# A change to a kernel

A Trainium2 kernel in raw Bass. Each change is traced through the code before it is run; then its result is given, and at the end why.

## The inputs

From the reference program:

~~~python
kernel_name = 'mk_macaron_d1_jaxref_r4_77d11f'
_drawn_inputs = setup_inputs
def setup_inputs(seed: int=0):
    np.random.seed(seed)
    _w = jnp.asarray
    def _L0_attn_setup():
        import jax, jax.numpy as jnp
        import numpy as np
        D_MODEL = 512
        N_HEAD = 16
        HEAD_DIM = D_MODEL // N_HEAD
        SCALE = 1.0 / HEAD_DIM ** 0.5
        key = jax.random.key(seed)
        kx, kq, kk, kv, ko = jax.random.split(key, 5)
        std = 1.0 / np.sqrt(D_MODEL)
        return {'x': jax.random.normal(kx, (2, 512, D_MODEL), dtype=jnp.float32), 'w_q': jax.random.normal(kq, (D_MODEL, D_MODEL), dtype=jnp.float32) * std, 'w_k': jax.random.normal(kk, (D_MODEL, D_MODEL), dtype=jnp.float32) * std, 'w_v': jax.random.normal(kv, (D_MODEL, D_MODEL), dtype=jnp.float32) * std, 'w_o': jax.random.normal(ko, (D_MODEL, D_MODEL), dtype=jnp.float32) * std}
    _L0_attn_in = _L0_attn_setup()
    def _L0_ffn_setup():
        import jax, jax.numpy as jnp
        import numpy as np
        @jax.custom_vjp
        def ste_sign(x):
            return jnp.sign(x)
        def _ste_fwd(x):
            return (jnp.sign(x), None)
        def _ste_bwd(_, g):
            return (g,)
        ste_sign.defvjp(_ste_fwd, _ste_bwd)
        D_MODEL = 512
        D_HIDDEN = 2048
        key = jax.random.key(seed)
        k_x, k_up, k_dn = jax.random.split(key, 3)
        x = jax.random.normal(k_x, (2, 512, D_MODEL), dtype=jnp.float32)
        up_weight = jax.random.normal(k_up, (D_HIDDEN, D_MODEL), dtype=jnp.float32) * 0.02
        down_weight = jax.random.normal(k_dn, (D_MODEL, D_HIDDEN), dtype=jnp.float32) * 0.02
        up_scale = jnp.ones((D_HIDDEN,), dtype=jnp.float32)
        down_scale = jnp.ones((D_MODEL,), dtype=jnp.float32)
        output_scale = jnp.ones((1,), dtype=jnp.float32)
        return {'x': x, 'up_weight': up_weight, 'down_weight': down_weight, 'up_scale': up_scale, 'down_scale': down_scale, 'output_scale': output_scale}
    _L0_ffn_in = _L0_ffn_setup()
    _d = {'L0_attn_x': _L0_attn_in['x'], 'L0_attn_w_q': _L0_attn_in['w_q'], 'L0_attn_w_k': _L0_attn_in['w_k'], 'L0_attn_w_v': _L0_attn_in['w_v'], 'L0_attn_w_o': _L0_attn_in['w_o'], 'L0_ffn_up_weight': _L0_ffn_in['up_weight'], 'L0_ffn_down_weight': _L0_ffn_in['down_weight'], 'L0_ffn_up_scale': _L0_ffn_in['up_scale'], 'L0_ffn_down_scale': _L0_ffn_in['down_scale'], 'L0_ffn_output_scale': _L0_ffn_in['output_scale']}
    _x0 = _d['L0_attn_x']
    _d['L0_attn_x'] = jax.random.normal(jax.random.fold_in(jax.random.key(seed), 1), (2, 2048, 512), dtype=_x0.dtype)
    del _x0
    return _d
def setup_inputs(seed=0):
    import zlib
    import numpy as np
    out = dict(_drawn_inputs(seed))
    spreads = {'L0_ffn_up_scale': (1.0, 0.2), 'L0_ffn_down_scale': (1.0, 0.2)}
    factors = {'L0_attn_w_q': 8.0, 'L0_attn_w_k': 8.0, 'L0_attn_w_v': 8.0, 'L0_attn_w_o': 8.0}
    for name, (base, spread) in spreads.items():
        noise = np.random.default_rng([zlib.crc32(name.encode()), seed]).standard_normal(out[name].shape)
        drawn = base * np.exp(spread * noise) if base else spread * noise
        out[name] = jnp.asarray(drawn.astype(out[name].dtype))
    for name, factor in factors.items():
        out[name] = (out[name] * factor).astype(out[name].dtype)
    return out
~~~

## The kernel

This version passes the check below. Parts that the changes do not touch are left out, as marked.

~~~python
import concourse.bass as bass
from concourse import mybir
from contextlib import ExitStack
F32 = mybir.dt.float32
F32R = mybir.dt.float32r
ALU = mybir.AluOpType
ACT = mybir.ActivationFunctionType
AX = mybir.AxisListType
P = 128
BATCH, SEQ, D, HID = 2, 2048, 512, 2048
TOK = BATCH * SEQ
HEADS, HD = 16, 32
SCALE = 1.0 / HD ** 0.5
EPS = 1e-5
CH = 512
NCH = TOK // CH
DT = D // P
HT = HID // P
KT = SEQ // P
QC = SEQ // CH
NH = BATCH * HEADS
# ... lines 22 to 26 left out
HALF = (slice(0, DT // 2), slice(DT // 2, DT))
class Norm:
    def __init__(self, nc, ctx, tag, ones_mean):
        def sb(n, shape, dt=F32):
            return ctx.enter_context(nc.sbuf_tensor(f"{tag}_{n}", shape, dt))
        self.nc, self.ones = nc, ones_mean
        self.pair = sb("pair", [P, 2, CH])
        self.sum = sb("sum", [P, CH])
        self.sum_hi, self.sum_lo = sb("sum_hi", [P, CH], F32R), sb("sum_lo", [P, CH], F32R)
        self.var, self.std = sb("var", [P, CH]), sb("std", [P, CH])
        self.inv, self.tmp = sb("inv", [P, CH]), sb("tmp", [P, CH])
        self.cent = sb("cent", [P, DT, CH])
        self.work = sb("work", [P, DT, CH])
        self.mean_ps = ctx.enter_context(nc.psum_tensor(f"{tag}_mean", [P, CH], F32))
        self.var_ps = ctx.enter_context(nc.psum_tensor(f"{tag}_varps", [P, CH], F32))
# ... lines 42 to 44 left out
    def vector(self, dve, k, m, x, lo, hi):
# ... lines 46 to 48 left out
        if k == 0:
            ins = nc.vector.tensor_tensor(self.pair[:], x[:, 0:2, :], x[:, 2:4, :], ALU.add)
        elif k == 1:
            ins = nc.vector.tensor_tensor(self.sum[:], self.pair[:, 0, :], self.pair[:, 1, :], ALU.add)
        elif k == 2:
            ins = nc.vector.tensor_copy(self.sum_hi[:], self.sum[:])
        elif k == 3:
            ins = nc.vector.tensor_tensor(self.sum_lo[:], self.sum[:], f32(self.sum_hi[:]), ALU.subtract)
        elif k == 4:
            dve.wait_ge(self.pe, m * 2 + 1)
            mean = self.mean_ps[:].unsqueeze(1).to_broadcast([P, DT, CH])
            ins = nc.vector.tensor_tensor(self.cent[:], x, mean, ALU.subtract)
        elif k == 5:
            dve.wait_ge(self.act, m * NA + 1)
            ins = nc.vector.tensor_tensor(self.pair[:], self.work[:, 0:2, :], self.work[:, 2:4, :], ALU.add)
        elif k == 6:
            ins = nc.vector.tensor_tensor(self.sum[:], self.pair[:, 0, :], self.pair[:, 1, :], ALU.add)
        elif k == 7:
            ins = nc.vector.tensor_copy(self.sum_hi[:], self.sum[:])
        elif k == 8:
            ins = nc.vector.tensor_tensor(self.sum_lo[:], self.sum[:], f32(self.sum_hi[:]), ALU.subtract)
        elif k == 9:
            dve.wait_ge(self.pe, m * 2 + 2)
            ins = nc.vector.tensor_scalar(self.var[:], self.var_ps[:], EPS, None, ALU.add)
        elif k == 10:
            dve.wait_ge(self.act, m * NA + 2)
            ins = nc.vector.reciprocal(self.inv[:], self.std[:])
        elif k == 11:
            ins = nc.vector.scalar_tensor_tensor(self.tmp[:], self.var[:], -0.5, self.inv[:], ALU.mult, ALU.mult)
        elif k == 12:
            ins = nc.vector.tensor_tensor(self.tmp[:], self.tmp[:], self.inv[:], ALU.mult)
        elif k == 13:
            ins = nc.vector.scalar_tensor_tensor(self.inv[:], self.tmp[:], 1.5, self.inv[:], ALU.add, ALU.mult)
        elif k in (14, 15):
            h = HALF[k - 14]
            inv = self.inv[:].unsqueeze(1).to_broadcast([P, DT // 2, CH])
            ins = nc.vector.tensor_tensor(self.work[:, h, :], self.cent[:, h, :], inv, ALU.mult)
        else:
            h = HALF[k - 16]
            dve.wait_ge(self.act, m * NA + k - 13)
            ins = nc.vector.tensor_tensor(lo[:, h, :], self.work[:, h, :], f32(hi[:, h, :]), ALU.subtract)
        ins.then_inc(self.dve, 1)
    def scalar(self, act, k, m, hi):
        nc = self.nc
        act.wait_ge(self.dve, m * NV + (5, 10, 15, 16)[k])
        if k == 0:
            ins = nc.scalar.activation(self.work[:], self.cent[:], ACT.Square)
        elif k == 1:
            ins = nc.scalar.activation(self.std[:], self.var[:], ACT.Sqrt)
        else:
            h = HALF[k - 2]
            ins = nc.scalar.activation(hi[:, h, :], self.work[:, h, :], ACT.Copy)
        ins.then_inc(self.act, 1)
# ... lines 102 to 107 left out
class Stream:
    def __init__(self, nc, ctx, tag, ones_mean):
        def sb(n, dt=F32):
            return ctx.enter_context(nc.sbuf_tensor(f"{tag}_{n}", [P, DT, CH], dt))
        self.x = [sb(f"x{i}") for i in range(2)]
        self.out = sb("out")
        self.hi = [sb(f"hi{i}", F32R) for i in range(2)]
        self.lo = [sb(f"lo{i}", F32R) for i in range(2)]
# ... lines 116 to 124 left out
class Signs:
    def __init__(self, nc, ctx, tag, up_raw, down_raw, stages):
        self.nc, self.up_raw, self.down_raw, self.stages = nc, up_raw, down_raw, stages
        self.up = ctx.enter_context(nc.sbuf_tensor(f"{tag}_up_w", [P, DT, HID], F32R))
        self.down = ctx.enter_context(nc.sbuf_tensor(f"{tag}_down_w", [P, HT, D], F32R))
# ... lines 130 to 140 left out
        dst = self.up[:, q, :] if q < 4 else self.down[:, 4 * (q - 4):4 * (q - 3), :].rearrange("p a b -> p (a b)")
        self.nc.scalar.activation(dst, self.stage(q), ACT.Sign).then_inc(self.made, 1)
class HeadOut:
    def __init__(self, nc, ctx, att, sums_scr, inv_all):
        def sb(n, shape):
            return ctx.enter_context(nc.sbuf_tensor(f"head_{n}", shape, F32))
        self.nc, self.att, self.sums_scr, self.inv_all = nc, att, sums_scr, inv_all
        self.raw, self.total = sb("raw", [P, CH]), sb("total", [P, CH])
        self.tot_t, self.inv_t = sb("tot_t", [P, KT]), sb("inv_t", [P, KT])
        self.out_copied = ctx.enter_context(nc.semaphore("head_out_copied"))
        self.sums_copied = ctx.enter_context(nc.semaphore("head_sums_copied"))
        self.out_stored = ctx.enter_context(nc.semaphore("head_out_stored"))
        self.sums_moved = ctx.enter_context(nc.semaphore("head_sums_moved"))
        self.inv_stored = ctx.enter_context(nc.semaphore("head_inv_stored"))
        self.divided = ctx.enter_context(nc.semaphore("head_divided"))
    def copy_out(self, act, H, o_ps):
        if not isinstance(H, int) or H > 0:
            act.wait_ge(self.out_stored, 16 * QC * H)
        self.nc.scalar.activation(self.raw[:], o_ps[:], ACT.Copy).then_inc(self.out_copied, 1)
# ... lines 160 to 166 stand in the diff
            eng.dma_start(self.att[bass.ds(row, HD), bass.ds(col + c * CH, CH)], self.raw[c * HD:(c + 1) * HD, :]).then_inc(self.out_stored, 16)
    def move_sums(self, eng, H, head, col):
        eng.wait_ge(self.sums_copied, H + 1)
        eng.dma_start(self.sums_scr[:, :], self.total[0:P:HD, :]).then_inc(self.sums_moved, 16)
        eng.wait_ge(self.sums_moved, 32 * H + 16)
        if not isinstance(H, int) or H > 0:
            eng.wait_ge(self.divided, H)
        eng.dma_start(self.tot_t[:], self.sums_scr.rearrange("a (b c) -> (a b) c", c=KT)).then_inc(self.sums_moved, 16)
        eng.wait_ge(self.divided, H + 1)
        eng.dma_start(self.inv_all[bass.ds(head, 1), bass.ds(col, SEQ)].rearrange("a (b c) -> (a b) c", c=KT),
                      self.inv_t[:]).then_inc(self.inv_stored, 16)
    def invert(self, dve, H):
        dve.wait_ge(self.sums_moved, 32 * H + 32)
        if not isinstance(H, int) or H > 0:
            dve.wait_ge(self.inv_stored, 16 * H)
        self.nc.vector.reciprocal(self.inv_t[:], self.tot_t[:]).then_inc(self.divided, 1)
OP_LOADS = 16 * (1 + P // HD)
class OProj:
    def __init__(self, nc, ctx, st, att, wo, inv_all):
        self.nc, self.st, self.att, self.wo, self.inv_all = nc, st, att, wo, inv_all
        self.inv_b = ctx.enter_context(nc.sbuf_tensor("op_inv_b", [P, DT, CH], F32))
# ... lines 188 to 193 left out
    def bank(self, t):
        return (self.st.norm.mean_ps, self.st.norm.var_ps)[t % 2]
    def load(self, sp, m):
        sp.dma_start(self.st.norm.cent[:], chunk(self.att, m)).then_inc(self.loaded, 16)
        if not isinstance(m, int) or m > 0:
            sp.wait_ge(self.scaled, m)
        per = P // HD
        for i in range(per):
            src = self.inv_all[i::per, bass.ds(m * CH, CH)]
            sp.dma_start(self.inv_b[i * HD:(i + 1) * HD, :, :],
                         src.unsqueeze(0).to_broadcast([HD, DT, CH])).then_inc(self.loaded, 16)
# ... lines 205 to 207 left out
    def split_hi(self, act, m, j):
        act.wait_ge(self.scaled, m + 1)
        self.nc.scalar.activation(self.st.hi[j][:], self.st.norm.cent[:], ACT.Copy).then_inc(self.hi_done, 1)
# ... lines 211 to 214 left out
    def product(self, pe, m, j, t):
# ... lines 216 to 220 left out
        for dt in range(DT):
            for p, q in PARTS3:
                ins = self.nc.tensor.matmul(self.bank(t)[:], self.wo[p][:, dt, t * P:(t + 1) * P], parts[q][:, dt, :],
                                            start=(dt == 0 and (p, q) == (0, 0)),
                                            stop=(dt == DT - 1 and (p, q) == (1, 0)))
        ins.then_inc(self.ready, 1)
    def add(self, dve, m, j, t):
        dve.wait_ge(self.ready, DT * m + t + 1)
        x = self.st.x[j][:, t, :]
        self.nc.vector.tensor_tensor(x, self.bank(t)[:], x, ALU.add).then_inc(self.added, 1)
def chunk(ap, n):
    return ap[:, :, bass.ds(n * CH, CH)]
def ffn_phase(nc, tag, st, signs, x_in, x_out, next_in, vecs, qkv_stage=None, oproj=None):
    with ExitStack() as ctx:
        def sb(n, shape, dt=F32):
            return ctx.enter_context(nc.sbuf_tensor(f"{tag}_{n}", shape, dt))
        def ps(n):
            return ctx.enter_context(nc.psum_tensor(f"{tag}_{n}", [P, CH], F32))
        def sem(n):
            return ctx.enter_context(nc.semaphore(f"{tag}_{n}"))
        RING, RAW = 4, 2
        hid_hi, hid_lo = sb("hid_hi", [P, RING, CH], F32R), sb("hid_lo", [P, RING, CH], F32R)
        hid = sb("hid", [P, RAW, CH])
        norm, x, parts = st.norm, st.x, (st.hi, st.lo)
        up_ps = [ps(f"up{i}") for i in range(2)]
        down_ps = [ps(f"down{i}") for i in range(DT)]
        up_ready = sem("up_ready")
        up_read = sem("up_read")
        hid_ready = sem("hid_ready")
        hid_used = sem("hid_used")
        down_read = sem("down_read")
# ... lines 252 to 265 left out
        with nc.Block() as block:
# ... lines 267 to 270 left out
            def ahead(last, j):
                return next_in is not None or not (last and j)
            @block.sync
            def _(sp):
                sp.sem_inc(out_stored, 16)
# ... lines 276 to 285 left out
                if qkv_stage:
                    for w, raw in enumerate(qkv_stage["raw"]):
                        sp.dma_start(qkv_stage["buf"][:, w], raw).then_inc(qkv_stage["loaded"], 16)
                def pair(cp, last):
                    for j in range(2):
                        n = 2 * cp + j
                        if oproj and not last:
# ... lines 293 to 295 left out
                        if not last:
                            st.load(sp, j, x_in, n + 2)
                        elif j == 0 and next_in is not None:
# ... lines 299 to 305 left out
            def _(dve):
                dve.sem_inc(hid_ready, RAW)
                dve.sem_inc(down_read, 1)
# ... lines 309 to 312 left out
                if oproj:
                    for t in range(DT):
                        oproj.add(dve, 0, 0, t)
# ... lines 316 to 321 left out
                def pair(cp, last):
                    for j in range(2):
                        n = 2 * cp + j
                        for ht in range(HT):
# ... lines 326 to 328 left out
                            if ahead(last, j):
                                if ht == ADD_AT:
                                    dve.wait_ge(st.loaded[1 - j], 16 * (cp + j) + 16)
                                if oproj and ADD_AT <= ht < ADD_AT + DT:
                                    oproj.add(dve, n + 1, 1 - j, ht - ADD_AT)
# ... lines 334 to 337 left out
                        if oproj and not last:
# ... lines 339 to 342 left out
                        for dt in range(DT):
                            ins = nc.vector.scalar_tensor_tensor(st.out[:, dt, :], down_ps[dt][:], vecs["down"][:, dt:dt + 1],
                                                                 x[j][:, dt, :], ALU.mult, ALU.add)
                        ins.then_inc(down_read, 1)
                pairs(dve, pair)
            @block.scalar
            def _(act):
                act.sem_inc(up_read, 2)
# ... lines 351 to 353 left out
                for k, upto in enumerate((2, 3, 5, 5) if oproj else (1, 3, 5, 5)):
# ... lines 355 to 380 left out
            def _(pe):
                pe.sem_inc(hid_used, RING)
# ... lines 383 to 388 left out
                def pair(cp, last):
                    for j in range(2):
                        n = 2 * cp + j
                        pe.wait_ge(norm.dve, NV * (n + 1))
                        for ht in range(HT + LAG):
                            if ht < HT:
                                pe.wait_ge(up_read, n * HT + ht + 1)
                                for dt in range(DT):
                                    for i, part in enumerate(parts):
                                        ins = nc.tensor.matmul(up_ps[ht % 2][:], signs.up[:, dt, ht * P:(ht + 1) * P],
                                                               part[j][:, dt, :], start=(dt == 0 and i == 0),
                                                               stop=(dt == DT - 1 and i == 1))
                                ins.then_inc(up_ready, 1)
                            if oproj and ADD_AT <= ht < ADD_AT + DT and ahead(last, j):
                                oproj.product(pe, n + 1, 1 - j, ht - ADD_AT)
                            if ht in PE_AT and not oproj and ahead(last, j):
                                norm.tensor(pe, PE_AT[ht], n + 1)
                            h = ht - LAG
                            if h >= 0:
# ... lines 408 to 412 left out
                                for dt in range(DT):
                                    for i, part in enumerate((hid_hi, hid_lo)):
                                        ins = nc.tensor.matmul(down_ps[dt][:], signs.down[:, h, dt * P:(dt + 1) * P],
                                                               part[:, h % RING, :], start=(h == 0 and i == 0),
                                                               stop=(h == HT - 1 and i == 1))
                                ins.then_inc(hid_used, 1)
                            if ht in PE_AT and oproj and ahead(last, j):
                                norm.tensor(pe, PE_AT[ht], n + 1)
                pairs(pe, pair)
def qkv_phase(nc, st, x_in, m0, l0, w_st, w_loaded, qk_parts, v_scr):
    with ExitStack() as ctx:
        def sb(n, shape, dt=F32):
            return ctx.enter_context(nc.sbuf_tensor(f"qkv_{n}", shape, dt))
        def sem(n):
            return ctx.enter_context(nc.semaphore(f"qkv_{n}"))
        w_hi, w_lo = sb("w_hi", [P, 3, DT, D], F32R), sb("w_lo", [P, 3, DT, D], F32R)
        norm, xh, xl = st.norm, st.hi, st.lo
        RING = 4
        o_hi, o_lo = sb("o_hi", [P, RING, CH], F32R), sb("o_lo", [P, RING, CH], F32R)
        o_v = sb("o_v", [P, RING, CH])
        out_ps = [ctx.enter_context(nc.psum_tensor(f"qkv_o{i}", [P, CH], F32)) for i in range(RING)]
        w_rounded, w_split = sem("w_rounded"), sem("w_split")
        out_ready = sem("out_ready")
        act_read = sem("act_read")
        out_read = sem("out_read")
        stored = [sem(f"stored{i}") for i in range(RING)]
        NT = 12
        PER = 80
        W_PARTS = [(slice(None), 0, slice(None), slice(i * P, (i + 1) * P)) for i in range(DT)] + [(slice(None), w) for w in (1, 2)]
        BEFORE = (16, 48, 80)
        with nc.Block() as block:
            @block.sync
            def _(sp):
                for s in range(RING):
                    sp.sem_inc(stored[s], 16)
# ... lines 448 to 450 left out
                def pair(cp, last):
                    for j in range(2):
                        n = 2 * cp + j
                        if not last:
                            sp.wait_ge(norm.dve, NV * (n + 1 + m0))
                            st.load(sp, j, x_in, n + 2)
                        for t in range(NT):
                            sp.wait_ge(out_read, RING + n * NT + t + 1)
                            s = t % RING
                            if t < 8:
                                rows = slice((t % 4) * P, (t % 4 + 1) * P)
                                for part, src in ((0, o_hi), (1, o_lo)):
                                    dst = qk_parts[t // 4][part][rows, bass.ds(n * CH, CH)]
                                    sp.dma_start(dst, f32(src[:, s, :])).then_inc(stored[s], 16)
                            else:
                                sp.dma_start(v_scr[bass.ds(n * CH + (t - 8) * P, P), :], o_v[:, s, :]).then_inc(stored[s], 16)
# ... lines 467 to 475 left out
            def _(dve):
                dve.sem_inc(out_read, RING)
                for i, part in enumerate(W_PARTS):
                    dve.wait_ge(w_rounded, i + 1)
                    nc.vector.tensor_tensor(w_lo[part], w_st[part], f32(w_hi[part]), ALU.subtract).then_inc(w_split, 1)
                def pair(cp, last):
                    for j in range(2):
                        n = 2 * cp + j
                        if not (last and j):
# ... lines 485 to 487 left out
                        for t in range(NT):
# ... lines 489 to 497 left out
                            if not (last and j):
# ... lines 499 to 504 left out
            def _(act):
                act.wait_ge(w_loaded, 48)
                for part in W_PARTS:
                    nc.scalar.activation(w_hi[part], w_st[part], ACT.Copy).then_inc(w_rounded, 1)
                def pair(cp, last):
                    for j in range(2):
                        n = 2 * cp + j
                        for t in range(NT):
                            s = t % RING
                            if t < 8:
                                act.wait_ge(stored[s], n * PER + BEFORE[t // 4])
                                act.wait_ge(out_ready, n * NT + t + 1)
                                nc.scalar.activation(o_hi[:, s, :], out_ps[s][:], ACT.Copy).then_inc(act_read, 1)
                            if not (last and j):
# ... lines 519 to 524 left out
            def _(pe):
                w = (w_hi, w_lo)
                def pair(cp, last):
                    for j in range(2):
# ... lines 529 to 531 left out
                        for t in range(NT):
# ... lines 533 to 536 left out
                            for dt in range(DT):
                                for a, b in PARTS3:
# ... lines 539 to 542 left out
                                    ins = nc.tensor.matmul(out_ps[t % RING][:], left, right,
                                                           start=(dt == 0 and (a, b) == (0, 0)),
                                                           stop=(dt == DT - 1 and (a, b) == (1, 0)))
                            ins.then_inc(out_ready, 1)
                            if t in PE_AT and not (last and j):
                                norm.tensor(pe, PE_AT[t], n + 1 + m0)
                with pe.Fori(0, NCH // 2 - 1) as cp:
                    pair(cp, False)
                pair(NCH // 2 - 1, True)
def bank_order(units, banks, second):
    ages, bank = list(range(banks)), []
    for i in range(units):
        b = ages.pop(1 if i in second else 0)
        ages.append(b)
        bank.append(b)
    assert ages == list(range(banks))
    last = {b: u - units for u, b in enumerate(bank)}
    freed = []
    for i, b in enumerate(bank):
        freed.append(last[b] + 1)
        last[b] = i
    return bank, freed
def attention_phase(nc, qk_parts, v_scr, head_out, ident, ones_sum, wo_raw, wo):
    NB = 4
    KQ, KM = 3 * HD, 3 * HD + 2
# ... lines 568 to 583 stand in the diff
        def ps(n):
            return ctx.enter_context(nc.psum_tensor(f"att_{n}", [P, CH], F32))
        def sem(n):
            return ctx.enter_context(nc.semaphore(f"att_{n}"))
        q_st = [sb(f"q{i}", [P, SEQ], F32R) for i in range(NB)]
        k_st = [sb(f"k{i}", [P, SEQ], F32R) for i in range(NB)]
# ... lines 590 to 601 stand in the diff
        neg_dve, neg_pe = sem("neg_dve"), sem("neg_pe")
# ... lines 603 to 612 stand in the diff
        with nc.Block() as block:
            def groups(eng, body):
                body(0, True, False)
                with eng.Fori(1, NH // NB - 1) as g:
                    body(g, False, False)
                body(NH // NB - 1, False, True)
            @block.sync
            def _(sp):
                def load(b, row, col):
                    for which, st in ((0, q_st[b]), (1, k_st[b])):
                        for i, part in enumerate(((0, 0, 1), (0, 1, 0))[which]):
                            sp.dma_start(f32(st[i * HD:(i + 1) * HD, :]),
                                         qk_parts[which][part][bass.ds(row, HD), bass.ds(col, SEQ)]).then_inc(loaded[b], 16)
                    sp.dma_start(v_st[b][:], v_scr[bass.ds(col, SEQ), bass.ds(row, HD)].rearrange("(t p) d -> p t d", p=P)
                                 ).then_inc(loaded[b], 16)
                def max_rows(b, H):
                    for r, rows in enumerate((neg_hi, neg_lo)):
                        sp.wait_ge(neg_dve, NEG * H + 2 + r)
                        sp.dma_start(f32(q_st[b][KQ + r:KQ + r + 1, :].rearrange("o (t p) -> o t p", p=P)),
                                     f32(rows[:])).then_inc(neg_loaded, 16)
                for b in range(3):
                    load(b, b * HD, 0)
                sp.dma_start(prob[PR - 1][:], wo_raw.rearrange("p a b -> p (a b)")).then_inc(wo_loaded, 16)
                max_rows(0, 0)
                def body(g, first, last):
                    for j in range(NB):
                        H = NB * g + j
                        if not (last and j):
                            sp.wait_ge(s_ready, UNITS * H)
                            sp.wait_ge(p_used, PR + KT * H)
                            X = H + 3
                            load((j + 3) % NB, X % HEADS * HD, X // HEADS * SEQ)
                        if not (first and j == 0):
                            Y = H - 1
                            head_out.store_out(sp, Y, Y % HEADS * HD, Y // HEADS * SEQ)
                            head_out.move_sums(sp, Y, Y % HEADS, Y // HEADS * SEQ)
                        if not (last and j == NB - 1):
                            max_rows((j + 1) % NB, H + 1)
                groups(sp, body)
                head_out.store_out(sp, NH - 1, (HEADS - 1) * HD, SEQ)
                head_out.move_sums(sp, NH - 1, HEADS - 1, SEQ)
                sp.wait_ge(head_out.out_stored, 16 * QC * NH)
                sp.wait_ge(head_out.inv_stored, 16 * NH)
            @block.gpsimd
            def _(pool):
                for b in range(NB):
                    nc.gpsimd.memset(f32(k_st[b][KQ:KM, :]), 1.0).then_inc(ones_set, 1)
                pool.sem_inc(summed, NA_)
                pool.wait_ge(ones_set, NB)
# ... lines 662 to 691 stand in the diff
                    if again:
                        dve.wait_ge(neg_loaded, 32 * h)
# ... lines 694 to 707 stand in the diff
                        for kt in range(KT):
# ... lines 709 to 719 stand in the diff
                                head_out.invert(dve, H - 1)
                groups(dve, body)
                head_out.invert(dve, NH - 1)
            @block.scalar
            def _(act):
                act.sem_inc(exp_done, SR)
                act.wait_ge(wo_loaded, 16)
                nc.scalar.activation(wo[0][:].rearrange("p a b -> p (a b)"), prob[PR - 1][:], ACT.Copy).then_inc(wo_done, 1)
                act.wait_ge(wo_done, 2)
                def body(g, first, last):
                    for j in range(NB):
                        H = NB * g + j
# ... lines 732 to 740 stand in the diff
                                                     scale=SCALE).then_inc(exp_done, 1)
                                if c == 1 and not (first and j == 0):
                                    if kt == G:
                                        act.wait_ge(p_used, PR + KT * H)
# ... lines 745 to 756 stand in the diff
                pe.wait_ge(ones_set, NB)
                def scores(H, j, kt, c):
                    i = kt * QC + c
# ... lines 760 to 770 stand in the diff
                def out_tile(H, b, kt):
                    pe.wait_ge(exp_done, SR + UNITS * H + QC * (kt + 1))
                    if kt == 0 and not (isinstance(H, int) and H == 0):
                        pe.wait_ge(head_out.out_copied, H)
                    for c in range(QC):
# ... lines 776 to 807 stand in the diff
                        pe.wait_ge(neg_loaded, 32 * (H + 1))
                        for u in range(NG):
# ... lines 810 to 826 stand in the diff
                                    out_tile(H, j, kt)
# ... lines 828 to 838 stand in the diff
        def sb(n, shape, dt=F32):
            return ctx.enter_context(nc.sbuf_tensor(n, shape, dt))
        def dram(n, shape, dt=F32):
            return nc.dram_tensor(n, shape, dt, kind="Internal").ap()
        x1 = dram("x_after_ffn", [P, DT, TOK])
        qk_parts = [[dram(f"{n}_{part}", [D, TOK]) for part in ("hi", "lo")] for n in ("q", "k")]
        v_scr = dram("v_rows", [TOK, D])
        att = dram("attention_out", [D, TOK])
        sums_scr, inv_all = dram("prob_sums", [QC, CH]), dram("prob_inverse", [HEADS, TOK])
        ones_mean = sb("ones_mean", [P, P], F32R)
        ones_sum = sb("ones_sum", [P, HD])
        ident = sb("ident", [P, P])
        up_s, down_s, out_s = sb("up_s", [P, HT]), sb("down_s", [P, DT]), sb("out_s", [P, 1])
        vecs = {"up": up_s, "down": down_s}
        const_loaded = ctx.enter_context(nc.semaphore("const_loaded"))
        const_set = ctx.enter_context(nc.semaphore("const_set"))
        scale_set = ctx.enter_context(nc.semaphore("scale_set"))
        with ExitStack() as span:
            st = Stream(nc, span, "s1", ones_mean)
            with nc.Block() as block:
# ... lines 859 to 865 left out
                def _(pool):
                    nc.gpsimd.memset(f32(ones_mean[:]), 1.0 / D)
                    nc.gpsimd.memset(ones_sum[:], 1.0)
# ... lines 869 to 885 left out
        with ExitStack() as span:
            wo = [span.enter_context(nc.sbuf_tensor(f"wo_{part}", [P, DT, D], F32R)) for part in ("hi", "lo")]
            head_out = HeadOut(nc, span, att, sums_scr, inv_all)
            attention_phase(nc, qk_parts, v_scr, head_out, ident, ones_sum, w_oT, wo)
# ... lines 890 to 893 left out
def kernel(L0_attn_x, L0_attn_w_q, L0_attn_w_k, L0_attn_w_v, L0_attn_w_o, L0_ffn_up_weight, L0_ffn_down_weight,
# ... lines 895 to 902 left out
    arrays = {
        "xT": tiles(x.reshape(TOK, D).T),
        "w_qT": tiles(np.asarray(L0_attn_w_q).T),
        "w_kT": tiles(np.asarray(L0_attn_w_k).T),
        "w_vT": tiles(np.asarray(L0_attn_w_v).T),
        "w_oT": tiles(np.asarray(L0_attn_w_o).T),
        "upT": tiles(np.asarray(L0_ffn_up_weight).T),
        "downT": tiles(np.asarray(L0_ffn_down_weight).T),
        "up_scale": np.ascontiguousarray(np.asarray(L0_ffn_up_scale).reshape(HT, P).T),
        "down_scale": np.ascontiguousarray(np.asarray(L0_ffn_down_scale).reshape(DT, P).T),
# ... lines 913 to 920 left out
    return np.ascontiguousarray(got.transpose(1, 0, 2).reshape(D, TOK).T).reshape(BATCH, SEQ, D)
~~~

## The check

Each version is built for the chip and then run in the instruction-level simulator with its race detector on. The run must end, and the outputs must be finite and agree with the reference within bounds. A version can fail by a data race, a semaphore race, a deadlock, NaN or inf, wrong values, a read of memory that it has not written, or a refusal by the build. The simulator fills memory that was never written with NaN and refuses most reads of bytes that still belong to an earlier tile.

## Change 1, to the kernel above

~~~diff
--- before.py
+++ after.py
@@ -160,7 +160,7 @@
     def copy_sums(self, act, H, t_ps):
         if not isinstance(H, int) or H > 0:
             act.wait_ge(self.sums_moved, 32 * H)
-        self.nc.scalar.activation(self.total[:], t_ps[:], ACT.Copy).then_inc(self.sums_copied, 1)
+        self.nc.scalar.activation(self.total[:], t_ps, ACT.Copy).then_inc(self.sums_copied, 1)
     def store_out(self, eng, H, row, col):
         eng.wait_ge(self.out_copied, H + 1)
         for c in range(QC):
@@ -568,16 +568,19 @@
     LEAD, G = 4, 2
     NG = KT // G
     PR = 8
-    SR, MR = 3, 3
+    SR = 3
     UNITS = KT * QC
     S_BANK, S_FREED = bank_order(UNITS, SR, (23, 46))
-    M_BANK, M_FREED = bank_order(UNITS, MR, (22, 51))
-    POOLED = (0, 1, 2, 3, 4, 6, 7, 9, 10, 12, 13)
-    DIRECT = tuple(kt for kt in range(KT) if kt not in POOLED)
-    NA_ = len(POOLED) - 1
+    PAIRS, AHEAD = KT * 2, LEAD * 2
+    SUMS_AT, TURN_AT = 4 * G, 14 * G
+    POOLED = (0, 1, 3, 5, 6, 8, 10, 11, 13, 15)
+    MOVED = tuple(kt for kt in range(KT) if kt not in POOLED)
+    NA_, ND_ = len(POOLED) - 1, len(MOVED)
     PER = 7 * 16
     TURN = KT - LEAD + 1
     NEG = 3
+    def bank(p):
+        return (p + (p >= SUMS_AT) + (p >= TURN_AT)) % 2
     with ExitStack() as ctx:
         def sb(n, shape, dt=F32):
             return ctx.enter_context(nc.sbuf_tensor(f"att_{n}", shape, dt))
@@ -590,12 +593,13 @@
         v_st = [sb(f"v{i}", [P, KT, HD]) for i in range(NB)]
         prob = [sb(f"p{i}", [P, SEQ]) for i in range(PR)]
         acc = [sb(f"acc{i}", [P, SEQ]) for i in range(2)]
-        row_max = [sb(f"row_max{i}", [P, KT, QC]) for i in range(2)]
+        dma_acc = [sb(f"dma_acc{i}", [P, SEQ]) for i in range(2)]
+        row_max = [sb(f"row_max{i}", [P, KT, 2]) for i in range(2)]
         neg_max = sb("neg_max", [P, KT])
         neg_hi, neg_lo = sb("neg_hi", [KT, P], F32R), sb("neg_lo", [KT, P], F32R)
         s_ps = [ps(f"s{i}") for i in range(SR)]
-        m_ps = [ps(f"m{i}") for i in range(MR)]
-        o_ps, t_ps = ps("o"), ps("t")
+        m_ps = [ctx.enter_context(nc.psum_tensor(f"att_m{i}", [P, 2 * CH], F32)) for i in range(2)]
+        o_ps = ps("o")
         loaded = [sem(f"loaded{i}") for i in range(NB)]
         ones_set = sem("ones_set")
         m_ready, m_read = sem("m_ready"), sem("m_read")
@@ -603,10 +607,11 @@
         neg_loaded = sem("neg_loaded")
         s_ready, exp_done = sem("s_ready"), sem("exp_done")
         p_used = sem("p_used")
-        summed = sem("summed")
+        summed, dma_summed = sem("summed"), sem("dma_summed")
+        move_begun = sem("move_begun")
         t_ready = sem("t_ready")
-        FIRST_AFTER = (TURN + 1 + LEAD) % KT * QC
-        t_bank = m_ps[M_BANK[FIRST_AFTER]]
+        sums_ps = m_ps[SUMS_AT % 2]
+        t_bank = m_ps[(TURN_AT + 1) % 2]
         wo_loaded, wo_done = sem("wo_loaded"), sem("wo_done")
         def adds_before(kt):
             return max(1, POOLED.index(kt))
@@ -662,30 +667,45 @@
                 pool.wait_ge(wo_done, 1)
                 nc.gpsimd.tensor_tensor(wo[1][:].rearrange("p a b -> p (a b)"), prob[PR - 1][:],
                                         f32(wo[0][:].rearrange("p a b -> p (a b)")), ALU.subtract).then_inc(wo_done, 1)
+                def add(H, j, first, kt):
+                    i = POOLED.index(kt)
+                    pool.wait_ge(exp_done, SR + UNITS * H + QC * (kt + 1))
+                    if i == 1:
+                        if not (first and j < 2):
+                            pool.wait_ge(t_ready, H - 1)
+                        a = prob[POOLED[0] % PR]
+                    else:
+                        pool.wait_ge(summed, NA_ * (H + 1) + i - 1)
+                        a = acc[j % 2]
+                    nc.gpsimd.tensor_tensor(acc[j % 2][:], a[:], prob[kt % PR][:], ALU.add).then_inc(summed, 1)
+                def move(H, j, first, kt):
+                    i = MOVED.index(kt)
+                    pool.wait_ge(exp_done, SR + UNITS * H + QC * (kt + 1))
+                    if i == 0:
+                        if not (first and j < 2):
+                            pool.wait_ge(t_ready, H - 1)
+                        pool.sem_inc(move_begun, 1)
+                        nc.gpsimd.dma_start(dma_acc[j % 2][:], prob[kt % PR][:]).then_inc(dma_summed, 16)
+                    else:
+                        pool.wait_ge(dma_summed, 16 * (ND_ * H + i))
+                        pool.sem_inc(move_begun, 1)
+                        nc.gpsimd.dma_start(dma_acc[j % 2][:], prob[kt % PR][:], accum_op=ALU.add).then_inc(dma_summed, 16)
                 def body(g, first, last):
                     for j in range(NB):
                         H = NB * g + j
-                        for i, kt in enumerate(POOLED):
-                            if i == 0:
-                                continue
-                            pool.wait_ge(exp_done, SR + UNITS * H + QC * (kt + 1))
-                            if i == 1:
-                                if not (first and j < 2):
-                                    pool.wait_ge(t_ready, H - 1)
-                                a = prob[POOLED[0] % PR]
+                        for kt in range(1, KT):
+                            if kt in POOLED:
+                                add(H, j, first, kt)
                             else:
-                                pool.wait_ge(summed, NA_ * (H + 1) + i - 1)
-                                a = acc[j % 2]
-                            nc.gpsimd.tensor_tensor(acc[j % 2][:], a[:], prob[kt % PR][:], ALU.add).then_inc(summed, 1)
+                                move(H, j, first, kt)
                 groups(pool, body)
             @block.vector
             def _(dve):
-                dve.sem_inc(m_read, MR)
-                def reduce_unit(T, odd, qt, c):
-                    dve.wait_ge(m_ready, QC * T + c + 1)
-                    nc.vector.tensor_reduce(row_max[odd][:, qt, c:c + 1], m_ps[M_BANK[qt * QC + c]][:], axis=AX.X, op=ALU.max).then_inc(m_read, 1)
-                def negate(T_end, odd):
-                    dve.wait_ge(m_read, MR + QC * T_end)
+                def reduce_pair(N, m, odd, qt, half):
+                    dve.wait_ge(m_ready, N + 1)
+                    nc.vector.tensor_reduce(row_max[odd][:, qt, half:half + 1], m_ps[m][:], axis=AX.X, op=ALU.max).then_inc(m_read, 1)
+                def negate(N_end, odd):
+                    dve.wait_ge(m_read, N_end)
                     nc.vector.tensor_reduce(neg_max[:], row_max[odd][:], axis=AX.X, op=ALU.max, negate=True).then_inc(neg_dve, 1)
                 def rows_out(h, again):
                     dve.wait_ge(neg_pe, h + 1)
@@ -694,14 +714,12 @@
                     nc.vector.tensor_copy(neg_hi[:], t_bank[0:KT, 0:P]).then_inc(neg_dve, 1)
                     dve.wait_ge(neg_dve, NEG * h + 2)
                     nc.vector.tensor_tensor(neg_lo[:], t_bank[0:KT, 0:P], f32(neg_hi[:]), ALU.subtract).then_inc(neg_dve, 1)
-                for qt in range(KT):
-                    for c in range(QC):
-                        reduce_unit(qt, 0, qt, c)
-                negate(KT, 0)
+                for n in range(PAIRS):
+                    reduce_pair(n, n % 2, 0, n // 2, n % 2)
+                negate(PAIRS, 0)
                 rows_out(0, False)
-                for qt in range(LEAD):
-                    for c in range(QC):
-                        reduce_unit(KT + qt, 1, qt, c)
+                for n in range(AHEAD):
+                    reduce_pair(PAIRS + n, n % 2, 1, n // 2, n % 2)
                 def body(g, first, last):
                     for j in range(NB):
                         H = NB * g + j
@@ -709,11 +727,12 @@
                             step_max = not (last and (j == NB - 1 or (j == NB - 2 and kt + LEAD >= KT)))
                             qt = (kt + LEAD) % KT
                             odd = (j + 1 + (kt + LEAD) // KT) % 2
-                            for c in range(QC):
+                            for half in range(2):
+                                p = 2 * kt + half
                                 if step_max:
-                                    reduce_unit(KT * (H + 1) + kt + LEAD, odd, qt, c)
-                                if kt == TURN - 1 and c == 0 and not (last and j == NB - 1):
-                                    negate(KT * (H + 2), (j + 1) % 2)
+                                    reduce_pair(PAIRS * (H + 1) + AHEAD + p, bank(p), odd, qt, half)
+                                if kt == TURN - 1 and half == 0 and not (last and j == NB - 1):
+                                    negate(PAIRS * (H + 2), (j + 1) % 2)
                             if kt == TURN and not (last and j == NB - 1):
                                 rows_out(H + 1, True)
                             if not (first and j == 0) and kt == 8:
@@ -732,9 +751,11 @@
                         for kt in range(KT):
                             act.wait_ge(p_used, KT * H + kt + 1)
                             old = (kt - PR) % KT
+                            h_old = H if kt >= PR else H - 1
                             if old in POOLED:
-                                h_old = H if kt >= PR else H - 1
                                 act.wait_ge(summed, NA_ * (h_old + 1) + adds_before(old))
+                            elif not (first and j == 0 and kt < PR):
+                                act.wait_ge(dma_summed, 16 * (ND_ * h_old + MOVED.index(old) + 1))
                             for c in range(QC):
                                 act.wait_ge(s_ready, UNITS * H + QC * kt + c + 1)
                                 nc.scalar.activation(prob[kt % PR][:, c * CH:(c + 1) * CH], s_ps[S_BANK[kt * QC + c]][:], ACT.Exp,
@@ -745,12 +766,12 @@
                                         head_out.copy_out(act, H - 1, o_ps)
                                     if kt == 2 * G:
                                         act.wait_ge(t_ready, H)
-                                        head_out.copy_sums(act, H - 1, t_ps)
+                                        head_out.copy_sums(act, H - 1, sums_ps[:, 0:CH])
                 groups(act, body)
                 act.wait_ge(p_used, PR + KT * NH)
                 head_out.copy_out(act, NH - 1, o_ps)
                 act.wait_ge(t_ready, NH)
-                head_out.copy_sums(act, NH - 1, t_ps)
+                head_out.copy_sums(act, NH - 1, sums_ps[:, 0:CH])
             @block.tensor
             def _(pe):
                 pe.sem_inc(p_used, PR)
@@ -760,11 +781,11 @@
                     pe.wait_ge(exp_done, SR + UNITS * H + S_FREED[i])
                     nc.tensor.matmul(s_ps[S_BANK[i]][:], k_st[j][0:KM, kt * P:(kt + 1) * P],
                                      q_st[j][0:KM, c * CH:(c + 1) * CH], start=True, stop=True).then_inc(s_ready, 1)
-                def maxima(b, T, qt, c):
-                    i = qt * QC + c
-                    pe.wait_ge(m_read, MR + QC * (T - qt) + M_FREED[i])
-                    nc.tensor.matmul(m_ps[M_BANK[i]][:], q_st[b][0:KQ, qt * P:(qt + 1) * P], k_st[b][0:KQ, c * CH:(c + 1) * CH],
-                                     start=True, stop=True).then_inc(m_ready, 1)
+                def maxima(m, b, qt, c):
+                    ins = nc.tensor.matmul(m_ps[m][:, c % 2 * CH:(c % 2 + 1) * CH], q_st[b][0:KQ, qt * P:(qt + 1) * P],
+                                           k_st[b][0:KQ, c * CH:(c + 1) * CH], start=True, stop=True)
+                    if c % 2:
+                        ins.then_inc(m_ready, 1)
                 def transpose_max(h):
                     pe.wait_ge(neg_dve, NEG * h + 1)
                     nc.tensor.transpose(t_bank[0:KT, 0:P], neg_max[:], ident[:]).then_inc(neg_pe, 1)
@@ -776,32 +797,39 @@
                         rows = slice(c * HD, (c + 1) * HD)
                         ins = nc.tensor.matmul(o_ps[rows, :], v_st[b][:, kt, :], prob[kt % PR][:, c * CH:(c + 1) * CH],
                                                start=(kt == 0), stop=(kt == KT - 1))
-                    if kt in DIRECT:
-                        if kt == DIRECT[0] and not (isinstance(H, int) and H == 0):
-                            pe.wait_ge(head_out.sums_copied, H)
-                        for c in range(QC):
-                            rows = slice(c * HD, (c + 1) * HD)
-                            ins = nc.tensor.matmul(t_ps[rows, :], ones_sum[:], prob[kt % PR][:, c * CH:(c + 1) * CH],
-                                                   start=(kt == DIRECT[0]), stop=False)
                     ins.then_inc(p_used, 1)
-                def pooled_sums(H, b2):
+                def sums(H, b2):
                     pe.wait_ge(summed, NA_ * (H + 2))
                     for c in range(QC):
                         rows = slice(c * HD, (c + 1) * HD)
-                        ins = nc.tensor.matmul(t_ps[rows, :], ones_sum[:], acc[b2][:, c * CH:(c + 1) * CH],
-                                               start=False, stop=True)
+                        nc.tensor.matmul(sums_ps[rows, 0:CH], ones_sum[:], acc[b2][:, c * CH:(c + 1) * CH], start=True, stop=False)
+                    pe.wait_ge(dma_summed, 16 * ND_ * (H + 1))
+                    for c in range(QC):
+                        rows = slice(c * HD, (c + 1) * HD)
+                        ins = nc.tensor.matmul(sums_ps[rows, 0:CH], ones_sum[:], dma_acc[b2][:, c * CH:(c + 1) * CH], start=False, stop=True)
                     ins.then_inc(t_ready, 1)
+                def half_free(N, H, p, first):
+                    if p == SUMS_AT + 1 and not first:
+                        pe.wait_ge(head_out.sums_copied, H)
+                    elif p == TURN_AT + 1:
+                        pe.wait_ge(neg_dve, NEG * (H + 2))
+                    elif p in (SUMS_AT, TURN_AT) or (p == SUMS_AT + 1 and first):
+                        pe.wait_ge(m_read, N)
+                    else:
+                        pe.wait_ge(m_read, N - 1)
                 pe.wait_ge(loaded[0], PER)
-                for qt in range(KT):
-                    for c in range(QC):
-                        maxima(0, qt, qt, c)
-                pe.wait_ge(m_read, MR + UNITS)
+                for n in range(PAIRS):
+                    if n >= 2:
+                        pe.wait_ge(m_read, n - 1)
+                    for c in (n % 2 * 2, n % 2 * 2 + 1):
+                        maxima(n % 2, 0, n // 2, c)
                 transpose_max(0)
                 pe.wait_ge(loaded[1], PER)
                 pe.wait_ge(neg_dve, NEG)
-                for qt in range(LEAD):
-                    for c in range(QC):
-                        maxima(1, KT + qt, qt, c)
+                for n in range(AHEAD):
+                    pe.wait_ge(m_read, PAIRS + max(n - 1, 0))
+                    for c in (n % 2 * 2, n % 2 * 2 + 1):
+                        maxima(n % 2, 1, n // 2, c)
                 def body(g, first, last):
                     for j in range(NB):
                         H = NB * g + j
@@ -810,17 +838,17 @@
                             for kt in range(G * u, G * u + G):
                                 step_max = not (last and (j == NB - 1 or (j == NB - 2 and kt + LEAD >= KT)))
                                 b, qt = ((j + 1) % NB, kt + LEAD) if kt + LEAD < KT else ((j + 2) % NB, kt + LEAD - KT)
-                                T = KT * (H + 1) + kt + LEAD
                                 if step_max and kt == KT - LEAD:
                                     pe.wait_ge(loaded[b], PER * (g + 1 + (j + 2) // NB))
                                 for c in range(QC):
                                     scores(H, j, kt, c)
                                     if step_max:
-                                        if kt == TURN + 1 and c == 0:
-                                            pe.wait_ge(neg_dve, NEG * (H + 2))
-                                        maxima(b, T, qt, c)
+                                        p = 2 * kt + c // 2
+                                        if c % 2 == 0:
+                                            half_free(PAIRS * (H + 1) + AHEAD + p, H, p, first and j == 0)
+                                        maxima(bank(p), b, qt, c)
                             if G * u <= TURN < G * u + G and not (last and j == NB - 1):
-                                pe.wait_ge(m_read, MR + UNITS * (H + 2) + (M_FREED[FIRST_AFTER] if step_max else 0))
+                                pe.wait_ge(m_read, PAIRS * (H + 1) + AHEAD + TURN_AT - 1 if step_max else PAIRS * (H + 2))
                                 transpose_max(H + 1)
                             for kt in range(G * u - G, G * u):
                                 if kt >= 0:
@@ -828,11 +856,13 @@
                                 elif not (first and j == 0):
                                     out_tile(H - 1, (j - 1) % NB, KT + kt)
                             if u == 1 and not (first and j == 0):
-                                pooled_sums(H - 1, (j - 1) % 2)
+                                if step_max:
+                                    pe.wait_ge(m_read, PAIRS * (H + 1) + AHEAD + SUMS_AT - 1)
+                                sums(H - 1, (j - 1) % 2)
                 groups(pe, body)
                 for kt in range(KT - G, KT):
                     out_tile(NH - 1, NB - 1, kt)
-                pooled_sums(NH - 1, (NH - 1) % 2)
+                sums(NH - 1, (NH - 1) % 2)
 def macaron_kernel(nc, xT, w_qT, w_kT, w_vT, w_oT, upT, downT, up_scale, down_scale, output_scale, outT):
     ctx = ExitStack()
     with ctx:
~~~

### Trace

1. Hunks in order.
   - `copy_sums` takes an access pattern.
   - Constants: `MR`, `M_BANK` and `DIRECT` go. `PAIRS`=32, `AHEAD`=8, `SUMS_AT`=8, `TURN_AT`=28 and `bank(p)` arrive. `POOLED` becomes ten tiles. `MOVED`=(2,4,7,9,12,14), so `NA_`=9 and `ND_`=6.
   - Buffers: two `dma_acc` [128,2048]. `row_max` shrinks. `m_ps` becomes two tensors of 1024 fp32. `t_ps` goes.
   - Semaphores: `dma_summed`, `move_begun`. Aliases: `sums_ps`=`m_ps[0]`, `t_bank`=`m_ps[1]`.
   - Pool: adds, plus DMA moves that copy or accumulate into `dma_acc`.
   - Vector: `reduce_pair` over 1024 columns.
   - Scalar: a wait on `dma_summed` before a slot is reused, and the new `copy_sums` source.
   - Tensor: `maxima` in pairs, `sums`, `half_free`, new waits.

2. Space. PSUM holds 3 banks of `s_ps`, 2×2 of `m_ps` and 1 of `o_ps`, which is 8 of 8. In SBUF the attention buffers are q 32, k 32, v 8, prob 64, acc 16 and dma_acc 16 KiB, with about 1.3 KiB of small ones. `wo` adds 16, the head buffers about 4 and the constants about 1.2. That is near 191 KiB against about 208 usable, which fits. The Trainium skill on DMA ties accumulate to the GpSimd queue, and `nc.gpsimd.dma_start(..., accum_op=ALU.add)` is there, fp32 to fp32. The operands are legal.

3. Does `bank(p)` give free tensors? p=6→0, 7→1, 8→1, 9→0, 26→1, 27→0, 28→0, 29→1, 31→1, and the next head's p=0→0. Pair number N is 32(H+1)+8+p, and H=0 p=0 gives 40, following 32 initial and 8 ahead pairs. `m_read` starts at 0, so pair N−2 is read at N−1.
   - The ordinary branch waits N−1, which is right wherever the tensor was last used two pairs earlier.
   - p=8 and p=28 wait N, because the preceding pair used the same tensor.
   - Pair 9 reuses `m_ps[0]` after the sums and waits `sums_copied` H.
   - Pair 29 waits `neg_dve` 3(H+2), the end of `rows_out(H+1)`.

   Each of these closes.

4. Can `sums(H-1)` collide with a reduce? It comes at the end of u=1, after p=4..7, and waits 32(H+1)+8+7, so p=6 has been read. Vector may then be reading p=7 in `m_ps[1]`, in other banks. For H=31 there is no such wait, but the transpose in H=30 waited `PAIRS * (H + 2)`=1024, all pairs. The final `sums(31)` has no `sums_copied` wait. Its `out_tile` calls, however, wait for exponentials of head 31 that Scalar issues after `copy_sums(30)`, and that queue is strict FIFO. Four outputs land in four quadrants, each started with `start=True` and followed by `start=False`, so the accumulation bits hold.

5. Does the transpose fit? It follows kt=12,13 and waits count 32(H+1)+8+27, that is p=26 read from `m_ps[1]`. `negate` runs after p=24 with `m_read` 32(H+2), which is p≤23, the complete row of maxima. `rows_out` comes after p=27. Tensor issues p=28 into `m_ps[0]` while Vector reads `m_ps[1]`. At the start, ahead pair 1 reuses `m_ps[1]` only after `neg_dve` 3. No conflict appears.

6. Could sums and copies block each other? Tensor stops at p=9 of kt=4 after scoring c=0,1,2. Scalar copies the sums at kt=4, c=1, waiting `t_ready` H. `sums(H-1)` precedes u=2 and needs Pool to finish head H−1, which needs exponentials of H−1 already made and, through `t_ready`, sums that Tensor issued in earlier heads. Scalar's wait for tile 14 comes at kt=6. There is no cycle.

7. Pool adds. Initial `summed` is 9; add i of head H waits 9(H+1)+i−1; `sums(H)` waits 9(H+2). Slot reuse waits 9(h+1)+`adds_before`. Tile 0 is consumed by the add at i=1, and `max(1, ...)` covers it. The accumulator reuse waits `t_ready` H−1, the sums of H−2. This is consistent.

8. Moves within one head. Move i≥1 first runs `pool.wait_ge(dma_summed, 16 * (ND_ * H + i))`. For H=1, i=3 this is 144, all nine earlier moves, so each accumulate starts after the former has landed. Scalar's wait for tile 12, 16(6h+5), has only completed predecessors below it. Here the counts are unambiguous.

9. What orders the first move of a head after the last of the previous one? Move i=0 waits only `exp_done` and, from H=2 on, `t_ready` H−1. Take H=1.
   - Move (0,5), tile 14, is issued after `dma_summed` 80. Pool continues with the add of tile 15 and head 1's add of tile 1, neither of which waits on `dma_summed`.
   - Move (1,0) then waits for the exponential of head 1, tile 2. Scalar's reuse waits up to there concern old tiles 8, 9 and 10: `summed`, `dma_summed` 64 for tile 9, `summed`. The wait for tile 14, value 96, stands only at kt=6.
   - `t_ready` at i=0 is skipped for j<2; for later heads it names the sums of H−2.
   - `move_begun` is incremented, and no printed line waits on it.

   So moves (0,5) and (1,0) can be in flight together on one semaphore.

10. Who waits across that pair? Tensor in `sums(0)` waits `16 * ND_ * 1`=96, and Scalar at head 1, kt=6 waits 16(0+5+1)=96. With 80 counted, the remaining 16 may mix engine increments of the two moves. The skill's DMA page warns of exactly this: two DMAs in flight sharing a semaphore let an earlier wait pass before its data landed. It also says two DMAs on one queue are not ordered in completion. Tensor reaches its wait after scoring tiles 2 and 3 of head 1, so move (1,0) may already be issued.

11. Could timing close it? Two Pool adds over 2048 columns stand between the moves, so the earlier one will normally have landed. That is duration, not an order. Had the wait passed early, Tensor would read `dma_acc[0]` while the accumulate writes it, or Scalar would overwrite the slot being read.

12. Other semaphores in printed lines: `loaded[b]`, `neg_loaded`, `out_stored`, `sums_moved` and `inv_stored` let the next batch out only behind a wait that covers the former. `dma_summed` departs from that at each head boundary.

13. Weighing. PSUM rotation, counts, space and progress hold. The one fault is the unordered head boundary on `dma_summed`, where increments of (H−1,5) and (H,0) can both meet the wait of 96H. The forecast is a semaphore race report; a pass remains possible if the detector treats moves on one Pool queue as ordered or goes by observed timing.

Verdict before the run: it fails with a semaphore race (chance of passing: 36 in 100).

### Result

The version failed with a semaphore race.

~~~text
SemaphoreRace: PE (I-10266) waits for semaphore $147 att_dma_summed >= 96, which can be met by Pool (I-4812) (incremented it to 96) and also by Pool (I-4820) (incremented it to 112): on hardware the wait may pass after either.
~~~

## Trying a fix

Steps 9 and 10 found it. I-4812 raises att_dma_summed to 96, so it is move (0,5); I-4820, reaching 112, is move (1,0). Tensor's wait for 96 in `sums(0)` stands across both. Every non-first head's i=0 branch needs a wait on 16·6·H.

~~~diff
--- before.py
+++ after.py
@@ -685,4 +685,6 @@
                         if not (first and j < 2):
                             pool.wait_ge(t_ready, H - 1)
+                        if not (first and j == 0):
+                            pool.wait_ge(dma_summed, 16 * ND_ * H)
                         pool.sem_inc(move_begun, 1)
                         nc.gpsimd.dma_start(dma_acc[j % 2][:], prob[kt % PR][:]).then_inc(dma_summed, 16)
~~~

Each head's first move now starts after all 6H earlier moves have landed, so its increments follow those counted by the 96H waits of Tensor and Scalar. The new wait depends only on moves already issued, so it adds no cycle and changes no count. The remaining risk is a second fault, hidden by the first, in the PSUM rotation or in the left-out lines; the recounted waits there hold, so a pass is likely. Chance of passing: 85 in 100.

The patched version passed the check.

The pass confirms that the added wait removes the reported race and that no second fault stood behind it in the simulator, though the patched version was not run on a chip. It cures the fault. It gives up the overlap of a head's first move with the previous head's last one, and holds Pool's later adds behind it. A semaphore for each head parity, with the waits recounted, is an untried alternative.

## Why change 1 failed

The rule comes from the message (a wait that different increments can meet) and from the Trainium skill on DMA engines: two DMAs in flight on one semaphore can let an earlier wait pass before its data has landed. Before the change there were no moves. The sums came from Pool adds counted in `summed` and from Tensor's own matmuls. A chip can be harmed by this: PE may read `dma_acc[0]` before the last accumulate lands. Not run on a chip.

The trace in hindsight. The forecast was right. Steps 9 and 10 decided it, and both hold. The result settles the doubt left in step 13: the checker does not treat the increments of these two moves on one Pool queue as ordered. Step 10 also names Scalar's wait of 96 at kt=6 of head 1; the message reports only PE's, and the line added in the patched version guards both.

To carry over. When a change lets a chain of DMAs share one counting semaphore, check the first DMA of each round too: its increments must be ordered after the previous round's increments, as a wait for that round's full count before its issue makes them, or after every wait that counts the previous round. If they are ordered after neither, a consumer's wait can be met by the next round's increments.
